# A change to a kernel

A Trainium2 kernel in raw Bass. Each change is traced through the code before it is run; then its result is given, and at the end why.

## The inputs

From the reference program:

~~~python
kernel_name = 'mk_sandwich_d2_jaxref_r8_a190e8'
~~~

The reference program's inputs, by name, type and shape:

~~~text
L0_attn_x: float32 [4, 1024, 128]
L0_attn_norm_w: float32 [128]
L0_attn_norm_b: float32 [128]
L0_attn_qkv_w: float32 [384, 128]
L0_attn_qkv_b: float32 [384]
L0_attn_proj_w: float32 [128, 128]
L0_attn_proj_b: float32 [128]
L0_ffn_w_up: float32 [512, 128]
L0_ffn_w_down: float32 [128, 512]
L1_attn_Wq: float32 [128, 128]
L1_attn_bq: float32 [128]
L1_attn_Wk: float32 [128, 128]
L1_attn_bk: float32 [128]
L1_attn_Wv: float32 [128, 128]
L1_attn_bv: float32 [128]
L1_attn_Wo: float32 [128, 128]
L1_attn_bo: float32 [128]
L1_ffn_Wg: float32 [128, 24]
L1_ffn_W1: float32 [24, 128, 512]
L1_ffn_b1: float32 [24, 512]
L1_ffn_W2: float32 [24, 512, 128]
L1_ffn_b2: float32 [24, 128]
L1_ffn_ln_hid_w: float32 [4, 512]
L1_ffn_ln_hid_b: float32 [4, 512]
L1_ffn_ln_out_w: float32 [128]
L1_ffn_ln_out_b: float32 [128]
~~~

## The kernel

This version passes the check below. Parts that the changes do not touch are left out, as marked.

~~~python
from contextlib import ExitStack
import numpy as np
import concourse.bass as bass
from concourse import mybir
F32 = mybir.dt.float32
BF16 = mybir.dt.bfloat16
I32 = mybir.dt.int32
ALU = mybir.AluOpType
ACT = mybir.ActivationFunctionType
AX = mybir.AxisListType
P = 128
B, L, D = 4, 1024, 128
T = B * L // P
TB = L // P
FF = 512
FC = FF // P
CH = 512
NCH = B * L // CH
EPS = 1e-5
LN_EPS = 1e-6
HEADS, HD = 16, 8
NQ = HEADS // 4
class Chain:
    def __init__(self, engine, sem):
        self.engine, self.sem, self.n = engine, sem, 0
    def mark(self, op):
        op.then_inc(self.sem, 1)
        self.n += 1
        return op
    def wait(self):
        self.engine.wait_ge(self.sem, self.n)
    def run(self, op):
        self.mark(op)
        self.wait()
def stats_of(nc, chain, src, st, nt):
    for t in range(nt):
        chain.mark(nc.vector.bn_stats(st[:, t, :], src[:, t, :]))
    chain.wait()
# ... lines 39 to 62 left out
def load_projection_weights(sp, R, A, S):
    for dst, src in (("wab", "w_ab"), ("wv", "wv1_t"), ("bab", "b_ab"), ("cs", "cos_sin"), ("blk", "head_sum")):
        sp.dma_start(R["b_" + dst][:], A[src]).then_inc(R["proj_in"], 16)
# ... lines 66 to 74 left out
def first_layers(nc, R, A, S):
    with ExitStack() as ctx:
        sb = lambda n, s, d=F32: ctx.enter_context(nc.sbuf_tensor(n, s, d))
        pb = lambda n: ctx.enter_context(nc.psum_tensor(n, [P, 512], F32))
# ... lines 79 to 96 left out
        W = sb("a_w", [P, B, P])
# ... lines 98 to 128 left out
        n_var, n_std, n_scale, n_z, n_z_pool, n_mm1 = (sem("n_" + n) for n in ("var", "std", "scale", "z", "z_pool", "mm1"))
# ... lines 130 to 149 left out
        def _(act):
            for dst, src in ((wq, "wq_t"), (wk, "wk_t"), (wv, "wv"), (wvt, "wv_t"), (pj, "proj_t"),
                             (nw, "norm_w"), (nb, "norm_b"), (bvc, "bv")):
                act.dma_start(dst[:], A[src]).then_inc(w_in, 16)
# ... lines 154 to 156 left out
            for b in range(B):
# ... lines 158 to 160 left out
                nc.scalar.activation(r2[:, tb], v128[:, tb], ACT.Sqrt, bias=R["c_eps2"],
                                     scale=(1.0 + EPS) / D).then_inc(std_done, 1)
# ... lines 163 to 165 left out
            for b in range(B):
                act.wait_ge(nm_done, b + 1)
                nc.scalar.activation(W[:, b, :], pW[b][:, 0:P], ACT.Exp, bias=nm[:, b:b + 1],
                                     scale=1.0 / 32.0, accum_out=den[:, b:b + 1]).then_inc(exp_done, 1)
            def std(b):
                tb = slice(b * TB, (b + 1) * TB)
                act.wait_ge(var_done, B + b + 1)
                nc.scalar.activation(r1[:, tb], v128[:, tb], ACT.Sqrt, bias=R["c_eps"],
                                     scale=1.0 / D).then_inc(std_done, 1)
            def normed(b):
                act.wait_ge(nmr_done, b + 1)
                for t in range(b * TB, (b + 1) * TB):
                    y = nc.scalar.activation(Y[:, t, :], Y[:, t, :], ACT.Identity, bias=nmr[:, t:t + 1],
                                             scale=r1[:, t:t + 1])
                y.then_inc(y_done, 1)
            def f_std(b):
# ... lines 182 to 184 left out
                nc.scalar.activation(f_r2[:, tb], f_v128[:, tb], ACT.Sqrt, scale=1.0 / D).then_inc(f_std_done, 1)
# ... lines 186 to 188 left out
            def rms(b):
                tb = slice(b * TB, (b + 1) * TB)
                act.wait_ge(q_read, 2 * b + 2)
                nc.scalar.activation(q1[:, tb], ssq[:, tb], ACT.Sqrt, scale=1.0 / FF).then_inc(rms_done, 1)
            def deviations(b):
                tb = slice(b * TB, (b + 1) * TB)
                act.wait_ge(s_done, b + 1)
                nc.scalar.activation(q2[:, tb], f_v128[:, tb], ACT.Sqrt, scale=1.0 / D).then_inc(rms_done, 1)
            def output_normed(b, count=TB):
                act.wait_ge(scale_done, b + 1)
                for t in range(b * TB, b * TB + count):
                    u = nc.scalar.activation(f_Z[:, t, :], f_O[:, t, :], ACT.Identity, bias=f_nmr[:, t:t + 1],
                                             scale=q1[:, t:t + 1])
                u.then_inc(u_done, 1)
            def last_normed():
                act.wait_ge(scale_done, B)
                for j in range(4):
                    t = T - TB + j
                    u = nc.scalar.activation(f_Z[:, t, :], pD[0][:, j * P:(j + 1) * P], ACT.Identity,
                                             bias=f_nmr[:, t:t + 1], scale=q1[:, t:t + 1])
                u.then_inc(u_done, 1)
            def next_normed():
                act.wait_ge(n_scale, 1)
                for t in range(4):
                    z = nc.scalar.activation(R["Z"][:, t, :], X[:, t, :], ACT.Identity, bias=n_nmr[:, t:t + 1],
                                             scale=n_r1[:, t:t + 1])
# ... lines 215 to 218 left out
            def squared(k, f):
                act.wait_ge(h_done, FC * k + f + 1)
# ... lines 221 to 223 left out
            def f_normed(b):
                act.wait_ge(factors_done, 1)
                for t in range(b * TB, (b + 1) * TB):
                    z = nc.scalar.activation(f_Z[:, t, :], X[:, t, :], ACT.Identity, bias=f_nmr[:, t:t + 1],
                                             scale=f_r1[:, t:t + 1])
# ... lines 229 to 238 left out
            for k in range(NCH):
                if k + 1 < NCH and k != 1:
                    f_zt(k + 1)
                if k >= 2:
                    act.wait_ge(down_mm, k - 1)
                    act.wait_ge(sq_done, FC // 2 * (k - 1))
                for f in range(FC):
                    act.wait_ge(up_mm, FC * k + f + 1)
# ... lines 247 to 264 left out
            nc.scalar.activation(n_r1[:], n_v128[:], ACT.Sqrt, bias=R["c_eps"], scale=1.0 / D).then_inc(n_std, 1)
# ... lines 266 to 274 left out
        def _(pool):
# ... lines 276 to 297 left out
            for k in range(NCH - 1):
                pool.wait_ge(sq_done, FC // 2 * (k + 1))
                pool.wait_ge(sq_act, FC // 2 * (k + 1))
# ... lines 301 to 321 left out
        def _(v):
# ... lines 323 to 354 left out
            def normed(b):
# ... lines 356 to 359 left out
                c.wait()
# ... lines 361 to 413 left out
            def squares(k):
                for f in (1, 3):
                    v.wait_ge(h_done, FC * k + f + 1)
# ... lines 417 to 435 left out
            def f_variances(b):
                tb = slice(b * TB, (b + 1) * TB)
                c.wait()
# ... lines 439 to 462 left out
            def square_sums(k):
                v.wait_ge(sq_done, FC // 2 * (k + 1))
                v.wait_ge(sq_act, FC // 2 * (k + 1))
# ... lines 466 to 528 left out
            for k in range(NCH):
# ... lines 530 to 542 left out
                if k == 1:
# ... lines 544 to 549 left out
                    c.wait()
# ... lines 551 to 573 left out
        def _(pe):
            mm = nc.tensor.matmul
# ... lines 576 to 580 left out
            mm(pM[:, 2 * P:2 * P + 1], wvt[:], nb[:], start=True, stop=True).then_inc(bias_mm, 1)
            for b in range(B):
# ... lines 583 to 589 left out
                if b == 0:
                    pe.wait_ge(folded, 2)
                    pe.wait_ge(abs_done, 1)
                    mm(pM[:, 0:2], ones[:], ab[:], start=True, stop=True).then_inc(abs_mm, 1)
# ... lines 594 to 604 left out
            def t1(b):
# ... lines 606 to 608 left out
                mm(pU[b % 2][:, 0:P], gr[:, b, :], rows2[:, 1, :], start=False, stop=True).then_inc(t1_mm, 1)
            def score(b):
                pe.wait_ge(t1_done, b + 1)
                mm(pW[b][:, 0:P], wqs[:], T1[:, b, :], start=True, stop=False)
                mm(pW[b][:, 0:P], rows2[:, 0, :], rr[:, b, :], start=False, stop=True).then_inc(s_mm, 1)
            def m(b):
# ... lines 615 to 619 left out
                mm(pM[:, 0:P], W[:, b, :], pj[:], start=True, stop=True).then_inc(m_mm, 1)
            def n(b):
# ... lines 622 to 624 left out
                mm(pM[:, 2 * P:3 * P], ones[0:1, :], rows[:, 2, :], start=False, stop=True).then_inc(n_mm, 1)
# ... lines 626 to 668 left out
            def down(k):
                pe.wait_ge(h_done, FC * (k + 1))
# ... lines 671 to 723 left out
def load_queries(queue, S, Q, b, c, ts, sem):
    for a in range(2):
        for g, count in RUNS:
            src = S["q"][b, a, 0:count, :, ts].rearrange("s (r n h) t -> (s r) n h t", n=NQ, h=2)[:, c, :, :]
            queue.dma_start(Q[64 * a + 8 * g:64 * a + 8 * (g + count), :, :], src).then_inc(sem, 16)
def load_keys(queue, S, K, b, c, sem):
    for a in range(2):
        for g, count in RUNS:
            src = S["k"][b, a, 3 - count:3, :, :].rearrange("s (r n h) t -> (s r) n h t", n=NQ, h=2)[:, c, :, :]
            queue.dma_start(K[64 * a + 8 * g:64 * a + 8 * (g + count), :, :], src).then_inc(sem, 16)
# ... lines 734 to 740 left out
def second_projections(nc, R, A, S):
    with ExitStack() as ctx:
        sb = lambda n, s, d=F32: ctx.enter_context(nc.sbuf_tensor(n, s, d))
        pb = lambda n: ctx.enter_context(nc.psum_tensor(n, [P, 512], F32))
# ... lines 745 to 762 left out
        pN, pV = [pb("b_pn0"), pb("b_pn1")], pb("b_pv")
# ... lines 764 to 813 left out
        def _(act):
            def std(b):
                tb = slice(b * TB, (b + 1) * TB)
                act.wait_ge(var_done, b)
                nc.scalar.activation(r1[:, tb], v128[:, tb], ACT.Sqrt, bias=R["c_eps"],
                                     scale=1.0 / D).then_inc(std_done, 1)
# ... lines 820 to 822 left out
            def normed(k):
                act.wait_ge(scaled, k // 2)
                for t in range(4 * k, 4 * k + 4):
                    z = nc.scalar.activation(Z[:, t - TB, :], X[:, t, :], ACT.Identity, bias=nmr[:, t:t + 1],
                                             scale=r1[:, t:t + 1])
# ... lines 828 to 968 left out
        def _(pe):
            mm = nc.tensor.matmul
# ... lines 971 to 977 left out
            def norms(i):
# ... lines 979 to 982 left out
                mm(pN[b % 2][q0:q0 + 32, :], blk[:], sq[:, i % 2, :], start=True, stop=True).then_inc(n_mm, 1)
            pe.wait_ge(R["proj_in"], 6 * 16)
            for k in range(NCH):
                if k >= 2:
                    pe.wait_ge(zt_done, k - 1)
                for w in range(2):
# ... lines 989 to 993 left out
                    mm(pB[i % 2][:], wab[:, 2 * w + 1, :], zt, start=True, stop=True).then_inc(ab_mm, 1)
# ... lines 995 to 1008 left out
            mm(pT[0:1, 0:1], ok[:, 1:2], R["ones"][0:ROWS_N, 0:1], start=True, stop=True).then_inc(ok_mm, 1)
# ... lines 1010 to 1012 left out
        self.nc, self.R, self.S, self.again = nc, R, S, again
# ... lines 1014 to 1022 left out
        nc, R, S = self.nc, self.R, self.S
# ... lines 1024 to 1042 left out
        nc, R, NS = self.nc, self.R, self.NS
# ... lines 1044 to 1065 left out
        nc, R, NS = self.nc, self.R, self.NS
# ... lines 1067 to 1105 left out
GR = 4
GT = T // GR
NE = 24
CAP = -(-2 * GT * P // NE)
ROWS = 96
EB = 4
NB = NE // EB
TPB = 3
NT = NB * TPB
# ... lines 1115 to 1117 left out
NR = 9
# ... lines 1119 to 1126 left out
def place(stage, h, j):
    n = h * NT + j if stage in "xh" else h * 2 * GT + j
    return FIRST[f"{stage}{n // LENGTH[stage]}"] + n % LENGTH[stage]
def landed(engine, R, k):
    engine.wait_ge(R["landed"][k % FLIGHT], 16 * (k // FLIGHT + 1))
def gather(nc, R, k, dst, rows, idx, op=ALU.bypass):
    if k >= FLIGHT:
        landed(nc.gpsimd, R, k - FLIGHT)
    nc.gpsimd.indirect_dma_start(dst, None, rows, bass.IndirectOffsetOnAxis(ap=idx, axis=0),
                                 compute_op=op).then_inc(R["landed"][k % FLIGHT], 16)
def gather_x(nc, R, n):
    h, eb = n // NB, n % NB
# ... lines 1139 to 1141 left out
class Room:
    def __init__(self, *parts):
        self.parts, self.used = parts, [0] * len(parts)
    def take(self, *shape, dtype=F32):
        n = int(np.prod(shape))
        words = n if dtype in (F32, I32) else n // 2
        k = next(i for i, ap in enumerate(self.parts) if self.used[i] + words <= ap.shape[-1])
        flat = self.parts[k][:, self.used[k]:self.used[k] + words]
        self.used[k] += words
        if dtype != F32:
            flat = flat.bitcast(dtype)
        names = "abcd"[:len(shape)]
        return flat.rearrange("p (" + " ".join(names) + ") -> p " + " ".join(names), **dict(zip(names, shape)))
class Routes:
    def __init__(self, room, buffers):
# ... lines 1157 to 1161 left out
        self.p2, self.valid, self.sl, self.row, self.low, self.base, self.g = (room.take(2 * GT, 2) for _ in range(7))
        self.zs, self.gs = room.take(2 * GT), room.take(2 * GT)
        self.VAL = room.take(2 * GT, 2, 3)
        self.tok_i, self.tok = room.take(2 * GT, dtype=I32), room.take(2 * GT)
        self.pos_i, self.pos = room.take(ROWS, dtype=I32), room.take(ROWS)
        self.MAP = room.take(3, NB, EB)[0:ROWS]
        self.Mt = self.M.rearrange("p (h i) k e -> p h i (k e)", h=2)
def token_numbers(nc, pool, R, W, pair):
    n = 2 * pair
    nc.gpsimd.iota(W.tok_i, pattern=[[2 * P, 2], [TH * P, B], [P, 2]], base=0, channel_multiplier=1
                   ).then_inc(R["iota_done"], 1)
    nc.gpsimd.iota(W.pos_i, pattern=[[1, ROWS]], base=0, channel_multiplier=0).then_inc(R["iota_done"], 1)
# ... lines 1174 to 1180 left out
class Choice:
    def __init__(self, nc, v, c, R, W, pair):
        self.nc, self.v, self.c, self.R, self.W, self.pair = nc, v, c, R, W, pair
        flat = lambda ap: ap.rearrange("p h b r k -> p (h b r) k")[:, 2 * GT * pair:2 * GT * (pair + 1)]
        self.EX, self.eidx, self.quarter, self.take = (flat(R["EX"]), flat(R["eidx"]), flat(R["quarter"]),
                                                       R["take"][:, 2 * GT * pair:2 * GT * (pair + 1), :])
    def prefixes(self):
        nc, c, W = self.nc, self.c, self.W
        for k in range(2):
            c.mark(nc.vector.tensor_tensor(W.M[:, :, k, :], self.R["iota"].unsqueeze(1).broadcast_to([P, 2 * GT, NE]),
                                           self.eidx[:, :, k:k + 1].broadcast_to([P, 2 * GT, NE]), ALU.is_equal))
# ... lines 1192 to 1198 left out
    def positions(self, h, bank):
        self.v.wait_ge(self.R["pos_mm"], h + 1)
        hs = slice(h % 2 * GT, (h % 2 + 1) * GT)
        self.nc.vector.tensor_tensor(self.W.LP[:, hs, :, :].rearrange("p i k e -> p i (k e)"),
                                     bank[:, 0:GT * 2 * NE].rearrange("p (i q) -> p i q", i=GT),
                                     self.W.Mt[:, h % 2, :, :], ALU.mult).then_inc(self.R["pos_read"], 1)
    def gates(self):
        nc, c, W = self.nc, self.c, self.W
        self.v.wait_ge(self.R["ex_done"], self.pair + 1)
        c.run(nc.vector.tensor_reduce(W.zs, self.EX[:, :, 0:NE], AX.X, ALU.add))
        c.run(nc.vector.reciprocal(W.zs, W.zs))
        c.mark(nc.vector.tensor_copy(W.g[:, :, 0], W.zs))
        c.mark(nc.vector.tensor_tensor(W.g[:, :, 1], W.zs, self.EX[:, :, NE], ALU.mult))
        c.run(nc.vector.tensor_scalar(W.base, self.quarter, -64.0, None, ALU.mult))
        c.mark(nc.vector.scalar_tensor_tensor(W.base, self.eidx, float(ROWS), W.base, ALU.mult, ALU.add))
    def values(self):
        nc, c, W = self.nc, self.c, self.W
        self.v.wait_ge(self.R["pos_read"], 2 * self.pair + 2)
        c.run(nc.vector.tensor_reduce(W.p2, W.LP, AX.X, ALU.add))
        c.mark(nc.vector.tensor_scalar(W.valid, W.p2, CAP - 0.5, None, ALU.is_lt))
        c.run(nc.vector.tensor_scalar(W.sl, W.p2, float(CAP), None, ALU.min))
        c.mark(nc.vector.tensor_tensor(W.g, W.g, W.valid, ALU.mult))
        c.mark(nc.vector.tensor_scalar(W.row, W.sl, 63.5, None, ALU.is_gt))
        c.mark(nc.vector.tensor_scalar(W.low, W.sl, 31.5, None, ALU.is_gt))
        c.run(nc.vector.tensor_tensor(W.base, W.base, W.sl, ALU.add))
        c.mark(nc.vector.tensor_tensor(W.gs, W.g[:, :, 0], W.g[:, :, 1], ALU.add))
        c.run(nc.vector.tensor_tensor(W.row, W.row, W.low, ALU.add))
        c.run(nc.vector.tensor_scalar(W.gs, W.gs, 1e-9, None, ALU.max))
        c.mark(nc.vector.reciprocal(W.gs, W.gs))
        c.mark(nc.vector.scalar_tensor_tensor(W.row, W.row, float(ROWS), W.base, ALU.mult, ALU.add))
        self.v.wait_ge(self.R["tok_done"], 2 * self.pair + 2)
        c.run(nc.vector.tensor_tensor(W.VAL[:, :, :, 0], W.tok.unsqueeze(2).broadcast_to([P, 2 * GT, 2]), W.valid, ALU.mult))
# ... lines 1231 to 1239 stand in the diff
            self.v.wait_ge(self.R["map_mm"], h)
        hs = slice(h % 2 * GT, (h % 2 + 1) * GT)
        q = W.p2[:, hs, :].rearrange("p i k -> p (i k)")
        nc.vector.tensor_tensor(W.HOT[h % n], W.pos.unsqueeze(1).broadcast_to([P, 2 * GT, ROWS]),
                                q.unsqueeze(2).broadcast_to([P, 2 * GT, ROWS]), ALU.is_equal).then_inc(self.R["hot_done"], 1)
        nc.vector.tensor_tensor(
            W.PAY[h % n], W.M[:, hs, :, :].rearrange("p i k e -> p (i k) e").unsqueeze(2).broadcast_to([P, 2 * GT, 3, NE]),
            W.VAL[:, hs, :, :].rearrange("p i k q -> p (i k) q").unsqueeze(3).broadcast_to([P, 2 * GT, 3, NE]),
            ALU.mult).then_inc(self.R["hot_done"], 1)
    def map_rows(self, h, bank):
        nc, R, MAP = self.nc, self.R, self.W.MAP
        self.v.wait_ge(R["map_mm"], h + 1)
# ... lines 1252 to 1259 stand in the diff
        self.v.wait_ge(R["last_mm"], h + 1)
        nc.vector.tensor_copy(R["G128"][:, h, :].rearrange("p (e j) -> p e j", j=TPB), slots[:, 2, :, :])
        nc.vector.tensor_copy(R["IDX"][:, h, :, :].rearrange("p q (e j) -> p q e j", j=TPB),
                              slots[:, 0:2, :, :]).then_inc(R["rows_done"], 1)
def position_products(nc, R, W, bank, h, i):
    o = bank[:, i * 2 * NE:(i + 1) * 2 * NE]
    mm = nc.tensor.matmul
    mm(o, R["before"], W.M[:, h % 2 * GT + i, :, :].rearrange("p k e -> p (k e)"), start=True, stop=False)
    mm(o, R["onesb"], W.PF[:, h % 2, i, :], start=False, stop=False)
    last = mm(o[:, NE:2 * NE], R["onesb"], W.PF[:, h % 2, GT, 0:NE], start=False, stop=True)
    if i == GT - 1:
        last.then_inc(R["pos_mm"], 1)
def map_products(nc, R, W, bank, h, ms):
    n = len(W.HOT)
    for m in ms:
        last = nc.tensor.matmul(bank[0:ROWS, 0:3 * NE], W.HOT[h % n][:, m, :], W.PAY[h % n][:, m, :, :].rearrange("p q e -> p (q e)"),
# ... lines 1276 to 1278 left out
def last_products(nc, pe, R, W, bank, h):
    pe.wait_ge(R["map_read"], h + 1)
    for j in range(TPB):
        for g in range(EB):
            last = nc.tensor.matmul(bank[32 * g:32 * g + 32, j * 3 * NB:(j + 1) * 3 * NB],
                                    R["ident"][0:ROWS, 32 * j:32 * j + 32], W.MAP[:, :, :, g], start=True, stop=True)
    last.then_inc(R["last_mm"], 1)
def late_products(nc, pe, R, OT, k, i, bank):
# ... lines 1287 to 1290 left out
    for j in range(TH):
# ... lines 1292 to 1295 left out
        if i == 3:
            last = nc.tensor.matmul(bank[:, j * NE:(j + 1) * NE], OT[:, j * P:(j + 1) * P], R["wg"][:], start=True, stop=True)
    last.then_inc(R["late_mm"], 1)
class LateChain:
    def __init__(self, nc, v, c, R, OT, banks):
        self.nc, self.v, self.c, self.R, self.OT, self.banks = nc, v, c, R, OT, banks
        self.st, self.top, self.ix, self.low, self.LG = (R[n] for n in ("l_st", "l_top", "l_ix", "l_low", "l_lg"))
        self.mean, self.v128, self.r1, self.t1, self.t2 = R["l_small"]
    def read(self, p, i):
        nc, R = self.nc, self.R
# ... lines 1306 to 1309 left out
        if i == 1:
            if p:
                self.v.wait_ge(R["x_out"], 16 * p)
            op = nc.vector.tensor_tensor(R["SO"][:], bank[:].rearrange("p (t d) -> p t d", t=TH),
                                         R["bo"][:].unsqueeze(1).broadcast_to([P, TH, D]), ALU.add)
        if i == 3:
            op = nc.vector.tensor_copy(self.LG[:], bank[:, 0:TH * NE].rearrange("p (t e) -> p t e", t=TH))
# ... lines 1317 to 1320 left out
    def statistics(self, src):
        stats_of(self.nc, self.c, src, self.st, TH)
# ... lines 1323 to 1328 left out
    def output_normed(self):
# ... lines 1330 to 1333 left out
        self.c.wait()
# ... lines 1335 to 1343 left out
    def choices(self, p):
        nc, c, R = self.nc, self.c, self.R
# ... lines 1346 to 1348 left out
        c.wait()
# ... lines 1350 to 1358 left out
        c.mark(nc.vector.tensor_copy(R["eidx"][:, hs, b, :, :], grouped(self.ix[:, :, 0:2])))
        c.run(nc.vector.tensor_scalar(self.low[:], self.ix[:, :, 0:2], 3, None, ALU.bitwise_and))
        last = nc.vector.tensor_copy(R["quarter"][:, hs, b, :, :], grouped(self.low[:]))
# ... lines 1362 to 1366 left out
def second_scores(nc, R, A, S):
    with ExitStack() as ctx:
        sb = lambda n, s, d=F32: ctx.enter_context(nc.sbuf_tensor(n, s, d))
# ... lines 1370 to 1378 left out
        O, W1, W2 = R["O"], R["W1"], R["W2"]
        room = Room(W2[:, EARLY:NE].rearrange("p e c d -> p (e c d)"))
        W = Routes(room, 2)
# ... lines 1382 to 1404 left out
        def _(sp):
# ... lines 1406 to 1428 left out
            sp.dma_start(R["lnh"][:], A["ln_hid"]).then_inc(R["ln_in"], 16)
# ... lines 1430 to 1445 left out
        def _(act):
            def half(k, first):
                for g in range(G):
                    for pair in range(2):
# ... lines 1450 to 1452 left out
                        nc.scalar.activation(E[g % 4][:, 2 * pair:2 * pair + 2, :],
                                             pS[BUFFER["score", 2 * g + pair]][:].rearrange("p (a s) -> p a s", a=2),
                                             ACT.Exp, scale=SCALE).then_inc(exp_done, 1)
# ... lines 1456 to 1462 left out
        def _(pool):
            BS, I3 = R["BS"], R["I3"]
# ... lines 1465 to 1469 left out
            nc.gpsimd.iota(iota_i[:], pattern=[[1, NE]], base=0, channel_multiplier=0).then_inc(c_done, 1)
# ... lines 1471 to 1477 left out
            nc.gpsimd.memset(I3[:], 0.0).then_inc(one_done, 1)
            for q in range(3):
                pool.wait_ge(one_done, q + 1)
                nc.gpsimd.affine_select(out=I3[:], in_=I3[:], compare_op=ALU.not_equal, fill=1.0, base=-32 * q,
                                        pattern=[[-1, NE]], channel_multiplier=1).then_inc(one_done, 1)
            pool.wait_ge(b_done, 1)
            nc.gpsimd.tensor_copy(BS[:], bf).then_inc(split_done, 1)
            pool.wait_ge(split_done, 1)
            nc.gpsimd.tensor_tensor(bf, bf, BS[:], ALU.subtract).then_inc(split_done, 1)
            pool.wait_ge(split_done, 2)
            nc.gpsimd.tensor_copy(BS[32:64, :], bf[32:64, :]).then_inc(split_done, 1)
            nc.gpsimd.tensor_copy(BS[64:P, :], bf[64:P, :]).then_inc(split_done, 1)
            pool.wait_ge(split_done, 4)
            nc.gpsimd.tensor_tensor(bf[64:P, :], bf[64:P, :], BS[64:P, :], ALU.subtract).then_inc(split_done, 1)
            pool.wait_ge(split_done, 5)
            nc.gpsimd.tensor_copy(BS[64:P, :], bf[64:P, :]).then_inc(split_done, 1)
# ... lines 1494 to 1503 left out
        def _(v):
# ... lines 1505 to 1581 left out
            centre(bf[:, 0:FF].unsqueeze(1), bsum).then_inc(b_done, 1)
# ... lines 1583 to 1585 left out
        def _(pe):
# ... lines 1587 to 1647 left out
            def routes_read(k, hu):
# ... lines 1649 to 1652 left out
                if (k, hu) == (6, 2):
                    pe.wait_ge(R["map_read"], 1)
                if (k, hu) == (6, 3):
                    pe.wait_ge(R["rows_done"], 1)
                if (k, hu) == (7, 0):
                    pe.wait_ge(R["map_read"], 2)
# ... lines 1659 to 1688 left out
    sp.dma_start(R["x_tokens"][p // B][t:t + TH].rearrange("t p d -> p t d"), R["SO"][:]).then_inc(R["x_out"], 16)
    t = p % B * TB + p // B * TH
    sp.dma_start(R["x_rows"][t:t + TH].rearrange("t p d -> p t d"), R["X"][:, t:t + TH, :]).then_inc(R["x_saved"], 16)
def expert_layers(nc, R, A, DR):
    with ExitStack() as ctx:
        sb = lambda n, s, d=F32: ctx.enter_context(nc.sbuf_tensor(n, s, d))
# ... lines 1695 to 1706 stand in the diff
        quarters = [values[:, i * FF:(i + 1) * FF] for i in range(B * TB * D // FF)]
        GA = quarters[0:NGA]
        places = [q.rearrange("p (t d) -> p t d", d=D) for q in quarters]
        base = lambda h, half, i: places[(0 if h == GR - 1 else NGA) + 2 * i + half]
        YN, XO = (lambda h, half: base(h, half, 0)), (lambda h, half: base(h, half, 1))
        spare = X[:].rearrange("p t d -> p (t d)")
        ring = [HS[:, t, :] for t in range(NT)] + [spare[:, t * FF:(t + 1) * FF] for t in range(NR * TPB - NT - 1)]
        ring.append(R["SO"][:].rearrange("p t d -> p (t d)"))
        row = lambda t: ring[t % (NR * TPB)]
        space = Room(values, YA[:].rearrange("p t k d -> p (t k d)"))
        OT = space.take(CH)
        W = Routes(space, 1)
        squares = R["O"][:].rearrange("p t d -> p (t d)")
        free = R["EX"].rearrange("p h b r e -> p (h b r e)")[:, 0:2 * GT * (NE + 1)]
        lno = free[:, 0:2 * D].rearrange("p (k d) -> p k d", k=2)
        ssq, r1 = (free[:, 2 * D + NT * i:2 * D + NT * (i + 1)] for i in range(2))
        sto = free[:, 292:292 + 6 * GT].rearrange("p (t s) -> p t s", s=6)
        omean, ov, or1, ot1, ot2 = (free[:, 340 + GT * i:340 + GT * (i + 1)] for i in range(5))
        pX, pH, pN = pb("e_px"), [pb("e_ph0"), pb("e_ph1")], [pb("e_pn0"), pb("e_pn1")]
        pY = [pb("e_py0"), pb("e_py1")]
# ... lines 1727 to 1733 left out
        h_out = [sem(f"e_h_out{h}") for h in range(GR)]
        ys_out = [sem(f"e_ys_out{i}") for i in range(2)]
        vs = sem("e_vec")
        block = ctx.enter_context(nc.Block())
        NU = GR * NB
# ... lines 1739 to 1743 left out
        def beside(m):
            return (m + NR,) if m % NB < 2 * NB - NR and m // NB + 1 < GR else ()
        @block.sync
        def _(sp):
            def h_store(n):
                for j in range(TPB):
                    m = n * TPB + j
                    sp.wait_ge(hs_done, m + 1)
                    sp.dma_start(DR["h"][n // NB][m % NT, :, :], row(m)).then_inc(h_out[n // NB], 16)
# ... lines 1753 to 1759 stand in the diff
                for b in range(2):
                    t = (2 * half + b) * TB + 2 * h
                    sp.dma_start(DR["out"][t * P:(t + 2) * P, :].rearrange("(t p) d -> p t d", p=P),
                                 XO(h, half)[:, 2 * b:2 * b + 2, :]).then_inc(out_done[half], 16)
            def x_load(h, half):
                if h == GR - 1:
                    sp.wait_ge(add_done, kept_adds(GR * NT))
# ... lines 1767 to 1779 left out
            for m in range(NU):
# ... lines 1781 to 1788 left out
                if m == NB - 1:
                    sp.wait_ge(R["rows_done"], GR)
# ... lines 1791 to 1801 left out
            for half in range(2):
                sp.wait_ge(out_done[half], 32 * GR)
        @block.gpsimd
        def _(pool):
# ... lines 1806 to 1814 left out
            def partners(first, end):
                h = first // NB
                pool.wait_ge(h_out[h], 16 * NT)
                if h:
                    pool.wait_ge(R["rows_done"], GR)
                for t in range(first * TPB, end * TPB):
                    n = kept_adds(t)
                    if t // TPB in ACCUMULATED:
                        dst, op = row(t), ALU.add
# ... lines 1824 to 1827 left out
                    gather(nc, R, place("h", h, t - h * NT), dst, DR["h"][h].rearrange("t p f -> (t p) f"),
                           IDX[:, h, 1, t - h * NT:t - h * NT + 1], op)
            def results(first, end):
                h = first // GT
                for i in range(2):
                    pool.wait_ge(ys_out[i], (h + 1) * NB // 2 * 16)
                if h >= 1:
                    pool.wait_ge(ya_read, 2 * h + (end - h * GT - 1) // (GT // 2) - 1)
                else:
# ... lines 1837 to 1843 stand in the diff
            inputs(10, 11)
            partners(4, 5)
            inputs(11, 12)
            partners(5, 6)
            inputs(12, 16)
            partners(6, 8)
# ... lines 1850 to 1879 left out
        def _(pe):
            mm = nc.tensor.matmul
            def x_transposes(n):
                for j in range(TPB):
                    landed(pe, R, place("x", n // NB, n % NB * TPB + j))
# ... lines 1885 to 1889 left out
            def up(n):
# ... lines 1891 to 1893 left out
                for j in range(TPB):
# ... lines 1895 to 1897 left out
                    experts = range(n % NB * EB, (n % NB + 1) * EB)
                    for q, e in enumerate(experts):
                        mm(pH[m % 2][32 * q:32 * q + 32, :], XT[n % 2][:, j * P + 32 * q:j * P + 32 * q + 32],
                           W1[:, e, :], start=True, stop=False)
                    for q, e in enumerate(experts):
                        last = mm(pH[m % 2][32 * q:32 * q + 32, :], I3[:, e:e + 1].broadcast_to([P, 32]),
                                  BS[:, 0:FF], start=False, stop=True)
                    last.then_inc(h_mm, 1)
            def h_transposes(m, c):
                k = FC * m + c
# ... lines 1908 to 1911 left out
                for j in range(TPB):
                    tr = nc.tensor.transpose(pN[k % 2][:, j * P:(j + 1) * P],
                                             row(m * TPB + j)[:, c * P:(c + 1) * P], ident[:])
                tr.then_inc(hn_mm, 1)
            def down(m, c):
                eb, out = m % NB, pY[m % 2]
                if c == 0:
                    if m >= 2:
# ... lines 1920 to 1931 stand in the diff
                if h == GR - 1:
                    pe.wait_ge(R["rows_done"], h)
                map_products(nc, R, W, pM, h, range(2 * GT))
                last_products(nc, pe, R, W, pM, h)
            late = lambda i: late_products(nc, pe, R, OT, HB, i, pN[i % 2])
            late(0)
# ... lines 1938 to 1942 left out
            for m in range(NU):
                for n in ahead_of(m)[0:1]:
                    up(n)
                if m == 0:
                    pe.wait_ge(R["pf_done"], 2)
                    for h in (2, 3):
                        for i in range(GT):
                            position_products(nc, R, W, pY[h - 2], h, i)
# ... lines 1951 to 1954 left out
                if m % NB == 0:
                    for c in range(FC):
# ... lines 1957 to 1959 left out
                for c in range(FC):
# ... lines 1961 to 1968 left out
        def _(act):
# ... lines 1970 to 1974 left out
            def hidden(n):
                if n + 1 < NU:
                    xt(n + 1)
                for j in range(TPB):
                    m = n * TPB + j
                    act.wait_ge(h_mm, m + 1)
                    if n >= NR and j == 0:
                        act.wait_ge(hn_mm, FC * (n - NR + 1))
                    if n == NB and j == 0:
                        act.wait_ge(R["x_saved"], 16 * HB)
                    nc.scalar.activation(row(m), pH[m % 2][:], ACT.Copy,
                                         scale=G128[:, n // NB, m % NT:m % NT + 1]).then_inc(hs_done, 1)
            def square(t):
                if t // TPB in ACCUMULATED:
                    landed(act, R, place("h", t // NT, t % NT))
# ... lines 1990 to 1993 left out
                nc.scalar.activation(squares, row(t), ACT.Square,
                                     accum_out=ssq[:, t % NT:t % NT + 1]).then_inc(sq_done, 1)
            def root(m):
                act.wait_ge(sq_done, TPB * (m + 1))
                ts = slice(m % NB * TPB, (m % NB + 1) * TPB)
                nc.scalar.activation(r1[:, ts], ssq[:, ts], ACT.Sqrt, bias=R["c_ln_eps"],
                                     scale=1.0 / FF).then_inc(std_done, 1)
            def std(m):
                for t in range(m * TPB, (m + 1) * TPB):
                    square(t)
                root(m)
            def relu(m, ahead):
                h = m // NB
                for c in range(FC):
                    k = FC * m + c
# ... lines 2009 to 2017 stand in the diff
                        if c == TPB - 1:
                            root(ahead)
            xt(0)
            for n in range(NB):
                hidden(n)
# ... lines 2023 to 2025 left out
            for h in range(GR):
# ... lines 2027 to 2043 left out
            for i, (h, half, eps) in enumerate(ROOTS):
                ts = slice(half * GT // 2, (half + 1) * GT // 2)
                act.wait_ge(ov_done, i + 1)
                nc.scalar.activation(or1[:, ts], ov[:, ts], ACT.Sqrt, bias=R["c_ln_eps" if eps == LN_EPS else "c_eps"],
                                     scale=1.0 / D).then_inc(od_done, 1)
        @block.vector
        def _(v):
            c = Chain(v, vs)
            chain = LateChain(nc, v, c, R, OT, [pN[i % 2] for i in range(NX)])
            choice = Choice(nc, v, c, R, W, 1)
            def added(m):
                if m in ACCUMULATED:
                    return
                for t in range(m * TPB, (m + 1) * TPB):
                    landed(v, R, place("h", t // NT, t % NT))
                    nc.vector.tensor_tensor(row(t), row(t), GA[kept_adds(t) % NGA], ALU.add).then_inc(add_done, 1)
            def normed(m):
                ts = slice(m % NB * TPB, (m % NB + 1) * TPB)
                v.wait_ge(std_done, m + 1)
                c.run(nc.vector.reciprocal(r1[:, ts], r1[:, ts]))
                for t in range(m * TPB, (m + 1) * TPB):
                    y = nc.vector.tensor_scalar(row(t), row(t), r1[:, t % NT:t % NT + 1], None, ALU.mult)
                y.then_inc(n_done, 1)
            def result(m):
                h, eb = m // NB, m % NB
# ... lines 2069 to 2076 stand in the diff
                ts = slice(half * n, (half + 1) * n)
                for i in range(n):
                    c.mark(nc.vector.bn_stats(sto[:, half * n + i, :], YN(h, half)[:, i, :]))
                c.wait()
                last = finish_stats(nc, c, sto[:, ts, :], omean[:, ts], ov[:, ts], ot1[:, ts], ot2[:, ts], D)
                if (h, half, eps) in ROOTS:
# ... lines 2083 to 2088 left out
                for i in range(n):
                    y, t = YN(h, half)[:, i, :], half * n + i
                    c.mark(nc.vector.tensor_scalar(y, y, omean[:, t:t + 1], or1[:, t:t + 1], ALU.subtract, ALU.mult))
                c.wait()
            def collected(h, half):
                y, ya = YN(h, half), YA[:, half * GT // 2:(half + 1) * GT // 2, :, :]
                v.wait_ge(yn_in[half], 64 * (h + 1))
                for j in range(GT * half, GT * half + GT):
                    landed(v, R, place("y", h, j))
# ... lines 2098 to 2102 left out
            def output(h, half):
                y, x = YN(h, half), XO(h, half)
                for k, op in ((0, ALU.mult), (1, ALU.add)):
                    c.run(nc.vector.tensor_tensor(y, y, lno[:, k:k + 1, :].broadcast_to([P, GT // 2, D]), op))
# ... lines 2107 to 2121 left out
            choice.positions(2, pY[0])
            choice.positions(3, pY[1])
# ... lines 2124 to 2144 left out
            for h in range(1, GR - 1):
# ... lines 2146 to 2181 left out
            m = (GR - 1) * NB
# ... lines 2183 to 2211 left out
SIGNALS = ("x_saved", "late_mm", "late_read", "yb_done", "x_out", "ex_ready", "ex_done", "pf_done", "pos_mm", "pos_read", "iota_done",
           "tok_done", "hot_done", "map_mm", "map_read", "last_mm", "rows_done", "ln_in", "w2_in")
def build(nc, A, out):
    with ExitStack() as ctx:
        sb = lambda n, s, d=F32: ctx.enter_context(nc.sbuf_tensor(n, s, d))
        consts = sb("consts", [P, 8])
        R = {
            "X": sb("x_res", [P, T, D]), "ident": sb("ident", [P, P]), "ones": sb("ones", [P, P]),
            "c_eps": consts[:, 0:1], "c_eps2": consts[:, 1:2], "c_ln_eps": consts[:, 2:3],
        }
        flag = sb("flag", [1, 8], I32)
        R["flag"] = flag[0:1, 0:1]
        R["V"] = sb("v_all", [P, UNITS, TB, 32])
        S = {n: nc.dram_tensor(f"parts_{n}", (B, 2, count, P // 2, L), BF16, kind="Internal").ap()
             for n, count in (("q", 3), ("k", 3))}
        S["sh"] = nc.dram_tensor("shifts", (B, 3, HEADS, L), BF16, kind="Internal").ap()
        R["qk"] = sb("qk", [P, 3 * L])
        kept = Room(R["qk"][:])
        R["K"], R["Q"] = ([kept.take(2, n, dtype=BF16) for i in range(2)] for n in (L, CH))
# ... lines 2231 to 2236 left out
        with ExitStack() as weights:
            projection_weights(nc, R, weights)
            with nc.sbuf_tensor("up_t", [P, FF], F32) as R["up_t"], nc.sbuf_tensor("down_t", [P, FF], F32) as R["down_t"]:
# ... lines 2240 to 2244 left out
        R["landed"] = [ctx.enter_context(nc.semaphore(f"landed{i}")) for i in range(FLIGHT)]
        R["W1"], R["W2"] = sb("w_1", [P, NE, FF]), sb("w_2", [P, NE, FC, D])
        R["x_tokens"] = [nc.dram_tensor(f"x_tokens{i}", (T // 2, P, D), F32, kind="Internal").ap() for i in range(2)]
        R["x_rows"] = nc.dram_tensor("x_rows", (T, P, D), F32, kind="Internal").ap()
        R["EX"] = sb("gate_exponents", [P, GR, B, 2, NE + 1])[:]
# ... lines 2250 to 2256 stand in the diff
        R["O"], R["SO"] = sb("l_o", [P, TH, D]), sb("l_so", [P, TH, D])
        R["wo"], R["bo"], R["wg"] = sb("l_wo", [P, P]), sb("l_bo", [P, P]), sb("l_wg", [P, NE])
        R["l_lg"], R["l_st"] = sb("l_lg", [P, TH, NE]), sb("l_st", [P, TH, 6])
        R["l_small"] = [sb(f"l_s{i}", [P, TH])[:] for i in range(5)]
        R["l_top"], R["l_ix"] = sb("l_top", [P, TH, 8]), sb("l_ix", [P, TH, 8], mybir.dt.uint32)
# ... lines 2262 to 2268 stand in the diff
    a = {k: np.asarray(v) for k, v in inputs.items()}
    f = lambda z: np.ascontiguousarray(z, dtype=np.float32)
    w, bq = a["L0_attn_qkv_w"], a["L0_attn_qkv_b"]
    got = {
        "x": f(a["L0_attn_x"].reshape(B * L, D)),
        "wq_t": f(w[0:D].T), "wk_t": f(w[D:2 * D].T), "wv": f(w[2 * D:]), "wv_t": f(w[2 * D:].T),
# ... lines 2275 to 2279 left out
        "w_down": f(a["L0_ffn_w_down"].T.reshape(FC, P, D).transpose(1, 0, 2).reshape(P, FF)),
# ... lines 2281 to 2302 left out
    got["b12"] = np.zeros((P, FF + EB * D), np.float32)
    for q in range(3):
        got["b12"][32 * q:32 * q + NE, 0:FF] = a["L1_ffn_b1"]
        got["b12"][32 * q:32 * q + NB, FF:] = a["L1_ffn_b2"].reshape(NB, EB * D)
    ln = np.stack([a["L1_ffn_ln_hid_w"], a["L1_ffn_ln_hid_b"]])
    got["ln_hid"] = f(ln.reshape(2, GR, FC, P).transpose(3, 0, 1, 2))
    got["ln_out"] = f(np.stack([a["L1_ffn_ln_out_w"], a["L1_ffn_ln_out_b"]]))
    return got
def kernel(**inputs):
# ... lines 2312 to 2315 left out
    A = {k: nc.dram_tensor(f"in_{k}", z.shape, mybir.dt.from_np(z.dtype), kind="ExternalInput").ap()
         for k, z in arrays.items()}
    out = nc.dram_tensor("out_x", (B * L, D), F32, kind="ExternalOutput").ap()
# ... lines 2319 to 2321 left out
~~~

## The check

Each version is built for the chip and then run in the instruction-level simulator with its race detector on. The run must end, and the outputs must be finite and agree with the reference within bounds. A version can fail by a data race, a semaphore race, a deadlock, NaN or inf, wrong values, a read of memory that it has not written, or a refusal by the build. The simulator fills memory that was never written with NaN and refuses most reads of bytes that still belong to an earlier tile. The race detector takes semaphore waits and drains, with what follows from them, as order. Queue order serves between TensorE's matmuls and transposes, except in the row-tile case below; on another engine it does not order a compute instruction's write after an earlier compute instruction's read, whatever the distance. It also counts as data races, when nothing orders them, two engines on one PSUM bank and 32-partition quadrant, reads included; two matmuls from different row tiles of one tiling mode into one bank and quadrant; and two Pool instructions in which different Q7 cores both read or both write the same 16 partitions, the cores being counted from each operand's start partition. A wait on an engine's compute instruction covers its earlier compute instructions. Most reads of SBUF or PSUM bytes last written under another tensor's name are refused, padding included.

## Change 1, to the kernel above

~~~diff
--- before.py
+++ after.py
@@ -1231,9 +1231,7 @@
         c.mark(nc.vector.tensor_tensor(W.VAL[:, :, :, 2], W.g, W.gs.unsqueeze(2).broadcast_to([P, 2 * GT, 2]), ALU.mult))
         for k in range(2):
             c.mark(nc.vector.tensor_tensor(W.VAL[:, :, k, 1], W.row[:, :, 1 - k], W.valid[:, :, k], ALU.mult))
-        c.wait()
-        c.run(nc.vector.scalar_tensor_tensor(W.g, self.eidx, float(ROWS), W.sl, ALU.mult, ALU.add))
-        c.mark(nc.vector.tensor_copy(self.take, W.g))
+        c.mark(nc.vector.tensor_copy(self.take, W.row))
     def spread(self, h):
         nc, W, n = self.nc, self.W, len(self.W.HOT)
         if h % 2 >= n:
@@ -1252,8 +1250,6 @@
         if h % 2:
             self.v.wait_ge(R["last_mm"], h)
         nc.vector.tensor_copy(MAP.rearrange("p q e r -> p (q e r)"), bank[0:ROWS, 0:3 * NE]).then_inc(R["map_read"], 1)
-        self.v.wait_ge(R["map_read"], h + 1)
-        nc.vector.tensor_copy(R["G96"][0:ROWS, h, :], MAP[:, 2, :, :].rearrange("p e r -> p (e r)"))
     def last_rows(self, h, bank):
         nc, R = self.nc, self.R
         slots = bank[:, 0:TPB * 3 * NB].rearrange("p (j q e) -> p q e j", j=TPB, q=3)
@@ -1695,12 +1691,12 @@
         pb = lambda n: ctx.enter_context(nc.psum_tensor(n, [P, 512], F32))
         sem = lambda n: ctx.enter_context(nc.semaphore(n))
         X, ident, W1, W2 = R["X"], R["ident"], R["W1"], R["W2"]
-        IDX, G128, G96, take, BS, I3, lnh = R["IDX"], R["G128"], R["G96"], R["take"], R["BS"], R["I3"], R["lnh"]
+        IDX, G128, take, BS, I3, lnh = R["IDX"], R["G128"], R["take"], R["BS"], R["I3"], R["lnh"]
         XS = R["XS"]
         kept = Room(R["qk"][:])
         XT = [kept.take(TPB * P) for i in range(2)]
         HT = [kept.take(TPB * P) for c in range(FC)]
-        YS = [kept.take(EB, D)[0:ROWS], sb("e_ys1", [ROWS, EB, D])]
+        YS = [kept.take(TPB, D), sb("e_ys1", [P, TPB, D])]
         HS = sb("e_hs", [P, NT, FF])
         YA = sb("e_ya", [P, GT, 2, D])
         values = R["V"][:].rearrange("p n t e -> p (n t e)")
@@ -1753,7 +1749,7 @@
             def y_store(m):
                 h, eb = m // NB, m % NB
                 sp.wait_ge(ys_done, m + 1)
-                sp.dma_start(DR["y"][h][eb * EB:(eb + 1) * EB, :, :].rearrange("e r d -> r e d"), YS[m % 2][:]
+                sp.dma_start(DR["y"][h][eb * TPB:(eb + 1) * TPB, :, :].rearrange("t p d -> p t d"), YS[m % 2][:]
                              ).then_inc(ys_out[m % 2], 16)
             def x_store(h, half):
                 sp.wait_ge(o_done, 2 * h + half + 1)
@@ -1837,7 +1833,7 @@
                     pool.wait_ge(R["rows_done"], GR)
                 for i in range(first - h * GT, end - h * GT):
                     for k in range(2):
-                        gather(nc, R, place("y", h, 2 * i + k), YA[:, i, k, :], DR["y"][h].rearrange("e r d -> (e r) d"),
+                        gather(nc, R, place("y", h, 2 * i + k), YA[:, i, k, :], DR["y"][h].rearrange("t p d -> (t p) d"),
                                take[:, h * GT + i, k:k + 1])
             inputs(4, 10)
             partners(0, 4)
@@ -1920,12 +1916,16 @@
                         pe.wait_ge(ys_done, m - 1)
                     else:
                         pe.wait_ge(R["pos_read"], GR - 1 + m)
-                    mm(out[0:ROWS, :], I3[:, eb:eb + 1].broadcast_to([P, ROWS]), BS[:, FF:FF + EB * D],
-                       start=True, stop=False, skip_group_check=True)
+                    for e in range(EB):
+                        mm(out[32 * e:32 * e + 32, 0:TPB * D].rearrange("p (j d) -> p j d", j=TPB),
+                           I3[:, eb:eb + 1].broadcast_to([P, 32]),
+                           BS[:, FF + e * D:FF + (e + 1) * D].unsqueeze(1).broadcast_to([P, TPB, D]),
+                           start=True, stop=False, skip_group_check=True)
                 pe.wait_ge(ht_done, FC * m + c + 1)
-                for e in range(EB):
-                    last = mm(out[0:ROWS, e * D:(e + 1) * D], HT[c][:, e * ROWS:(e + 1) * ROWS], W2[:, eb * EB + e, c, :],
-                              start=False, stop=c == FC - 1, skip_group_check=True)
+                for j in range(TPB):
+                    for e in range(EB):
+                        last = mm(out[32 * e:32 * e + 32, j * D:(j + 1) * D], HT[c][:, j * P + 32 * e:j * P + 32 * e + 32],
+                                  W2[:, eb * EB + e, c, :], start=False, stop=c == FC - 1, skip_group_check=True)
                 last.then_inc(y_mm, 1)
             def routes(h):
                 pe.wait_ge(R["hot_done"], 2 * (h + 1))
@@ -2009,9 +2009,7 @@
                     act.wait_ge(hn_mm, k + 1)
                     if m >= 1:
                         act.wait_ge(y_mm, FC * (m - 1) + c + 1)
-                    src = pN[k % 2][:, 0:TPB * P].rearrange("p (j g s) -> p j g s", j=TPB, g=EB)
-                    nc.scalar.activation(HT[c][:].rearrange("p (g j s) -> p j g s", g=EB, j=TPB), src,
-                                         ACT.Relu, bias=lnh[:, 1, h, c:c + 1], scale=lnh[:, 0, h, c:c + 1]
+                    nc.scalar.activation(HT[c][:], pN[k % 2][:, 0:TPB * P], ACT.Relu, bias=lnh[:, 1, h, c:c + 1], scale=lnh[:, 0, h, c:c + 1]
                                          ).then_inc(ht_done, 1)
                     if ahead // NB == h and c < TPB:
                         square(ahead * TPB + c)
@@ -2069,8 +2067,8 @@
                 v.wait_ge(y_mm, FC * (m + 1))
                 if m >= 2:
                     v.wait_ge(ys_out[m % 2], 16 * (m // 2))
-                nc.vector.tensor_tensor(YS[m % 2][:], pY[m % 2][0:ROWS, :].rearrange("p (e d) -> p e d", e=EB),
-                                        G96[0:ROWS, h, eb * EB:(eb + 1) * EB].unsqueeze(2).broadcast_to([ROWS, EB, D]),
+                nc.vector.tensor_tensor(YS[m % 2][:], pY[m % 2][:, 0:TPB * D].rearrange("p (j d) -> p j d", j=TPB),
+                                        G128[:, h, eb * TPB:(eb + 1) * TPB].unsqueeze(2).broadcast_to([P, TPB, D]),
                                         ALU.mult).then_inc(ys_done, 1)
             def normalise(h, half, eps):
                 n = GT // 2
@@ -2250,7 +2248,7 @@
         R["eidx"], R["quarter"] = (sb(n, [P, GR, B, 2, 2])[:] for n in ("experts_chosen", "quarter"))
         R["iota"] = sb("iota", [P, NE])[:]
         R["onesb"], R["before"] = (R["ones"][:, i * P // 2:(i + 1) * P // 2].bitcast(BF16) for i in range(2))
-        R["IDX"], R["G128"], R["G96"] = sb("rows_of", [P, GR, 2, NT], I32), sb("gate_of", [P, GR, NT]), sb("gate_96", [P, GR, NE])
+        R["IDX"], R["G128"] = sb("rows_of", [P, GR, 2, NT], I32), sb("gate_of", [P, GR, NT])
         R["take"], R["lnh"] = sb("take", [P, T, 2], I32), sb("ln_hid", [P, 2, GR, FC])
         R["XS"] = [sb(f"x_in{i}", [P, TPB, D]) for i in range(NXS)]
         R["BS"], R["I3"] = sb("bias_split", [P, FF + EB * D], BF16), sb("expert_hot", [P, NE], BF16)
@@ -2262,7 +2260,7 @@
         R["l_low"] = sb("l_low", [P, TH, 2], mybir.dt.uint32)
         DR = {"out": out,
               "h": [nc.dram_tensor(f"h_rows{h}", (NT, P, FF), F32, kind="Internal").ap() for h in range(GR)],
-              "y": [nc.dram_tensor(f"y_rows{h}", (NE, ROWS, D), F32, kind="Internal").ap() for h in range(GR)]}
+              "y": [nc.dram_tensor(f"y_rows{h}", (NT, P, D), F32, kind="Internal").ap() for h in range(GR)]}
         second_scores(nc, R, A, S)
         expert_layers(nc, R, A, DR)
 def layout(inputs):
~~~

### Trace

1. Hunks in order.
   - `values()`: a `c.wait()` and the `W.g` recomputation go; `take` is copied from `W.row`.
   - `map_rows`: the self-wait on `map_read` and the `G96` copy go.
   - `expert_layers`: `G96` is dropped; `YS` changes from [96,4,128] to [128,3,128].
   - `y_store` and `results`: DRAM `y` is addressed as (tile, partition).
   - `down`: bias and products go to four 32-partition column tiles, three column blocks each.
   - `relu`: `HT[c]` is written without permutation.
   - `result`: all 128 partitions, scaled by `G128`.
   - `build`: `G96` is gone and `y_rows` becomes (18,128,128).

2. Does `W.row` name the row that the new store fills? Constants: T = 32, GT = 8, CAP = ceil(2048/24) = 86, ROWS = 96, EB = 4, NB = 6, TPB = 3, NT = 18. With e = 4·eb+g and slot sl = 32j+s, `base` = 96e − 64g + sl, since `quarter` is `ix & 3` = g. `row` + `low` = [sl>63.5]+[sl>31.5] = j, so the final row is 96j + 96(4eb+g) − 64g + 32j + s = 128(3eb+j) + 32g + s. First: e=0, sl=0 gives 0. Middle: e=9, sl=40 gives eb=2, g=1, j=1, s=8, hence 128·7+40 = 936. Last: e=23, capped sl=86 gives 128·17+96+22 = 2294, below 2304. The store puts tile eb·3+j at partition 32g+s in exactly that row, so the index agrees.

3. Is `W.row` complete when `take` reads it? Its last write is a `c.mark`; the following `c.run(... W.VAL[:, :, :, 0] ...)` waits for the whole count. Both are [P,16,2], and the conversion to I32 is of exact integers. The next writers stand behind waits on `rows_done`, which Vector raises after this copy. The copy is safe.

4. What else did the removed waits cover? In `values()` the marked writes of `VAL[...,2]` and of `VAL[:, :, k, 1]` for k=0,1 were completed by `c.wait()` and by the `c.run` after it. Now nothing printed waits after them. `spread` then issues HOT (reads `W.p2`, waited) and PAY, which reads `W.VAL`. For h=0 or 2 its own `wait_ge(map_mm, h)` is skipped. Queue order between the last VAL write and PAY has two Vector instructions between, the `take` copy and HOT. The Trainium skill, on VectorE, measures a stale read only for consecutive instructions and says that one intervening DVE op removes it; the check's wording denies queue order explicitly for a write after a read, whatever the distance, and this pair is a read after a write. Whether the callers place a chain wait between `values()` and `spread()` lies in left-out lines (1505 to 1581, 2124 to 2144). This stays as an open risk, not a shown fault.

5. The removed `wait_ge(map_read, h + 1)` in `map_rows`: its only direct client was the `G96` copy reading MAP. `last_rows` waits for `last_mm`, which follows PE's wait on `map_read`. A second MAP write at odd h still waits for `last_mm` h. No printed reader of MAP on Vector remains.

6. Does `take` reach Pool in order? For h≥1 `results` sits behind `pool.wait_ge(R["rows_done"], GR)`; `rows_done` is raised by Vector after the pair-1 copy, and a wait covers earlier Vector instructions. Pair 0 is written in the previous block. This closes.

7. Who writes `G128` before `result` reads it? `last_rows` copies `slots[:, 2]` into index e·3+j, where its `e` is the expert block, matching `G128[:, h, eb * TPB:(eb + 1) * TPB]`. The partition is 32g+s because `last_products` puts g at 32g and selects MAP rows 32j..32j+31. Order: `result(m)` waits for `y_mm`, which follows `ht_done`, `hn_mm`, the normalisation, and the `h` gathers and hidden rows that depend on IDX; in `last_rows` IDX is written after `G128` and carries `rows_done`. That chain also completes the `G128` copy.

8. `relu` and `down`, layouts. `pN[:, j*P + p]` is the transpose of tile j, partition p. `HT[c]` keeps that order, 384 words. `HT[c][:, j*P+32e : +32]` is therefore expert e, slots 32j..32j+31, times `W2[:, eb*4+e, c, :]`, into partitions 32e.., columns 128j... For m=0: e=0, j=0 uses columns 0..31; e=3, j=2 uses 352..383. Ordering is unchanged: HT[c] is rewritten after `y_mm` FC(m−1)+c+1, whose increment is on the last matmul issued for that c, and TensorE completes in order.

9. Accumulation bits. The bias matmul for e has start=True and writes [32, 3, 128] = 384 columns at partitions 32e. By the Trainium skill on PSUM, that clears the bank in quadrant e only and sets its columns. No other start follows in that quadrant, so all 12 products per c, over four c, add. Quadrant 0 is not cleared by e=1. The row tile is always the full 128, so the tiles differ by column only, which may share a bank.

10. Bias operands: `I3[:, eb]` is hot at rows 32q+eb, q=0..2; `BS` row 32q+eb, columns FF+eD.. holds that split of b2 for expert 4eb+e. The stationary operand is broadcast to 32 as in `up`; the moving operand repeats through a zero step on a free dimension. Both are bf16 from SBUF, output 384 fp32 ≤ 512. This is legal.

11. Bank reuse. pY[0] and pY[1] held positions for h=2,3; m=0 waits for `pos_read` 3 and m=1 for 4, before partitions 96..127 are overwritten too. From m=2 `ys_done` m−1 holds PE until result(m−2) has read. Disjointness from Vector holds.

12. `result` has one PSUM input, SBUF `G128` and SBUF output, all from partition 0, shape [128,3,128]. `ys_out` guards reuse: m=2 waits for 16 and m=23 for 176, as one DMA per store. The store slices tiles 3eb..3eb+2, ending at 18, so all 2304 rows are written and the gathers' `ys_out` wait of 48(h+1) counts three stores per parity per h.

13. Space: qk holds 3072 words; XT 768, HT 1536, YS 384 make 2688. `e_ys1` shrinks from 2048 to 1536 bytes and `G96` disappears. Every printed use of `G96` is removed.

14. Weighing. Address arithmetic, PSUM bits, gate layout, DRAM rows and semaphore counts agree. The riskiest access is PAY reading `W.VAL` after the lost wait; the printed lines separate it by the `take` copy and HOT, and the callers may add a chain wait. If it is reported, it would be a data race. The more likely outcome is a pass.

Verdict before the run: it passes the check (chance of passing: 66 in 100).

### Result

The version failed with a data race.

~~~text
RaceCondition: Single-core race (core 0)
READ(e_ya) without proper synchronization with prior op WRITE(e_ya) which is DVE instruction #1364, but this READ is only synchronized with DVE instructions through #1363.
Prior Instruction I-13112 : DVE TensorTensor wait:S[e_vec]>=90 out=[dt.float32@e_ya_set+946:[[2048, 128], [3, 32]]] in=[dt.float32@e_ya_set+880:[[2048, 128], [1, 32]], dt.float32@e_ya_set+928:[[2048, 128], [1, 16], [0, 2]]] op=AluOpType.mult  update:S[e_vec]++1
Current Instruction I-13117 : DVE TensorTensor out=[dt.float32@v_all_set+2048:[[4096, 128], [1, 1152]]] in=[dt.bfloat16@e_ya_set:[[4096, 128], [24, 16], [0, 3], [1, 24]], dt.float32@e_ya_set+944:[[2048, 128], [1, 48], [0, 24]]] op=AluOpType.mult  update:S[x_hot_done]++1
~~~

## Trying a fix

Step 4 found it: #1364, writing `e_ya` from 946 at step 3, is the mark of `VAL[..., 2]`; I-13117 is PAY, reading 48 words from 944. Sync through #1363 stops at the `VAL[..., 0]` run. The removed `c.wait()` must return after the `VAL` marks, serving both pairs.

~~~diff
--- before.py
+++ after.py
@@ -1232,4 +1232,5 @@
         for k in range(2):
             c.mark(nc.vector.tensor_tensor(W.VAL[:, :, k, 1], W.row[:, :, 1 - k], W.valid[:, :, k], ALU.mult))
+        c.wait()
         c.mark(nc.vector.tensor_copy(self.take, W.row))
     def spread(self, h):
~~~

The restored wait covers all three marked `VAL` writes before either HOT or PAY is issued. `Chain.wait` adds no increment, so no count or space total moves. The `take` copy reads only `W.row`, already complete. The remaining risk is a fault hidden behind this early stop, in the column-tiled `down`, the new `YS` store or the `take` row numbers; their printed arithmetic agrees, so a pass is favoured. Chance of passing: 86 in 100.

The patched version passed the check.

The run confirms that the restored `c.wait()` removes the race and that no other fault lay behind it in the simulator; the patched version was not run on a chip. The patch cures the fault for the check with a real order, and gives up only the dropping of that one wait. "must return after the `VAL` marks" is too strict: `c.run` on the `take` copy would also finish them before PAY.

## Why change 1 failed

The deciding rule is the check's: waits and drains give order, and among compute instructions queue order serves only between TensorE's, except in the row-tile case. Before the change, the `c.wait()` and the `c.run` of the `W.g` recomputation both finished the VAL writes before `spread` could start.

On the chip the Trainium skill's VectorE page says DRAIN does not make a same-engine read-after-write safe, but also measured that one intervening DVE op removes the stale read. Here four instructions stand after the first pending VAL write and two after the last, so the chip is likely unharmed (not run). The same page reports that AWS's compiler wants a semaphore for such a pair.

On a chip. Only the checker objects to this; by the code and the pages no harm to the result on a chip follows (not run).

The trace in hindsight. Step 4 found the exact pair, "PAY, which reads `W.VAL`", and noted "Now nothing printed waits after them". It then discounted it: the check's wording "denies queue order explicitly for a write after a read". That sentence is an addition; the rule before it gives queue order, among compute instructions, to TensorE's alone, so a Vector read after write needs a wait or an explicit drain as well. The skill's measurement of silicon was set against the detector's rule, and step 14 leaned on callers that "may add a chain wait". The kernel before the change had `c.wait()` right after the VAL writes, and in `spread` both operands are read with no wait of their own when `h % 2 < n` skips `map_mm`. Those lines supported a race over a pass.

Step 6 also misreads a branch: in `results`, `pool.wait_ge(R["rows_done"], GR)` stands under `else`, so it is taken for h = 0, while h ≥ 1 waits for `ya_read` there. The patched version passed with those lines as they were, so the conclusion that `take` reaches Pool in order stands.

To carry over. When an edit deletes a wait together with the instruction that seemed to need it, list every marked write still pending there and find each one's next reader. On the Vector engine this race detector needs a wait or drain for read-after-write, even where the skill's measurement finds intervening ops enough.
